# A change to a kernel

A Trainium2 kernel in raw Bass for eight cores. Each change is traced through the code before it is run; then its result is given, and at the end why.

## The inputs

From the reference program:

~~~python
kernel_name = 'mk_sandwich_d1_jaxref_1024_9f6f2f'
~~~

The reference program's inputs, by name, type and shape, before any split over the cores:

~~~text
L0_attn_x: float32 [8, 2048, 1024]
L0_attn_ln1_w: float32 [1024]
L0_attn_ln1_b: float32 [1024]
L0_attn_Wqk: float32 [256, 1024]
L0_attn_bqk: float32 [256]
L0_attn_Wv: float32 [2048, 1024]
L0_attn_bv: float32 [2048]
L0_attn_Wg: float32 [2048, 1024]
L0_attn_bg: float32 [2048]
L0_attn_Wo: float32 [1024, 2048]
L0_attn_bo: float32 [1024]
L0_attn_ln2_w: float32 [1024]
L0_attn_ln2_b: float32 [1024]
L0_attn_gamma: float32 [4, 256]
L0_attn_beta: float32 [4, 256]
L0_attn_pos_emb: float32 [65]
L0_ffn_W_fc: float32 [4096, 1024]
L0_ffn_b_fc: float32 [4096]
L0_ffn_A_fc: float32 [16, 1024]
L0_ffn_B_fc: float32 [4096, 16]
L0_ffn_W_proj: float32 [1024, 4096]
L0_ffn_b_proj: float32 [1024]
L0_ffn_A_proj: float32 [16, 4096]
L0_ffn_B_proj: float32 [1024, 16]
~~~

## The kernel

This version passes the check below. Parts that the changes do not touch are left out, as marked.

~~~python
import math
import numpy as np
import concourse.bass as bass
import concourse.mybir as mybir
# ... lines 5 to 10 stand in the diff
NCORES = 8
T = 2048
D = 1024
DQK = 256
E = 2048
FF = 4096
G = 64
NT = T // 128
ND = D // 128
NF = FF // 128
EPS = 1e-5
PI = math.pi
INV2PI = 1.0 / (2.0 * PI)
# ... lines 24 to 29 stand in the diff
def proj_after(o1):
    return o1 >= 4 and o1 % 3 != 0
NP1 = sum(proj_after(o) for o in range(NF))
class Count:
    def __init__(self):
        self.n = 0
    def up(self):
        self.n += 1
        return 1
def build_nc():
    nc = bass.Bass("TRN2", target_bir_lowering=False)
    dr = lambda name, shape, dt, kind: nc.dram_tensor(name, shape, dt, kind=kind).ap()
    x_h = dr("x", [T, D], F32, "ExternalInput")
    wqk_h = dr("wqk", [128, 8 * DQK], F32, "ExternalInput")
    wv_h = dr("wv", [4, 128, 8 * 512], F32, "ExternalInput")
# ... lines 45 to 47 left out
    wpj_h = dr("wpj", [NF, 128, D], F32, "ExternalInput")
    afc_h = dr("afc", [128, 8 * 32], F32, "ExternalInput")
# ... lines 50 to 69 stand in the diff
    KB = 1024
    RU = 16512
    RW = RU + 64 * KB
    RY = RW + 64 * KB
    RX = RY + 32 * KB
# ... lines 75 to 80 left out
    TAB = at("TAB", 32768, BF16, RU)
    ZX = at("ZX", 32768, BF16, RU)
    ANG = at("ANG", 16384, F32, RU)
    TABv = TAB[:, :].rearrange("p (k s c) -> p k s c", k=4, s=16)
    ANGv = ANG[:, :].rearrange("p (k s c) -> p k s c", k=4, s=8)
    TURN = ANGv[:, :, 2, :]
    RND = ANGv[:, :, 3, :]
# ... lines 88 to 91 left out
    def zx_at(t):
        i = t % 8
        o = ((i // 2) * 16 + 11 + 2 * (i % 2)) * 512
        return ZX[:, o:o + 1024]
    V = at("V", 8192, BF16, RW)
    WA = at("WA", 4096, BF16, RW + 16 * KB)
    WC = at("WC", 4096, BF16, RW + 24 * KB)
    LKT = at("LKT", 4096, BF16, RW + 32 * KB)
    WB = at("WB", 4096, BF16, RW + 40 * KB)
    LQ = at("LQ", 4096, BF16, RW + 48 * KB)
# ... lines 102 to 124 left out
    def y_at(h, c, lo, n):
        o = (h * 8 + c) * 1024 + lo
        return Y[:, o:o + n]
    QK = at("QK", 2 * 1024, BF16, RX)
    UB = at("UB", 2 * 1024, BF16, RX + 4 * KB)
    LKF = at("LKF", 1024, BF16, RX + 8 * KB)
    QQ = at("QQ", 1024, BF16, RX + 10 * KB)
    QKK = at("QKK", 1024, BF16, RX + 12 * KB)
# ... lines 133 to 137 left out
    def stg_at(n):
        return STG[:, (n % 4) * 1024:(n % 4 + 1) * 1024]
    pos = [RC]
    def const(name, cols, dt):
        size = cols * (4 if dt == F32 else 2)
        t = at(name, cols, dt, pos[0])
        pos[0] += (size + 31) // 32 * 32
        return t
    LN2W = const("LN2W", D, BF16)
    LN2B = const("LN2B", D, BF16)
    T1 = const("T1", 1024, BF16)
# ... lines 149 to 164 stand in the diff
    EPSC = const("EPSC", 1, F32)
    E16 = const("E16", 1, F32)
    NE16 = const("NE16", 1, F32)
    PSC = const("PSC", 1, F32)
    ST6 = const("ST6", 4 * 12, F32)
    MV = const("MV", 2 * 8, F32)
    VR = const("VR", 2 * 4, F32)
# ... lines 172 to 177 stand in the diff
    QS2 = const("QS2", 8, F32)
# ... lines 179 to 181 left out
    def bank(b):
        return PP[b // 2][:, (b % 2) * 512:(b % 2 + 1) * 512]
    sm = nc.alloc_semaphore
    ld_s = sm("ld_consts")
# ... lines 186 to 190 left out
    stg_s = [sm("staged%d" % i) for i in range(4)]
    wqk_s = sm("ld_wqk")
    wv_s = [sm("ld_wv%d" % i) for i in range(4)]
    wg_s = [sm("ld_wg%d" % i) for i in range(4)]
# ... lines 195 to 197 left out
    st_s = [sm("x2_stored%d" % i) for i in range(3)]
# ... lines 199 to 204 stand in the diff
    vmm_s = sm("v_mm")
    gmm_s = sm("gate_mm")
    lktmm_s = sm("lkT_mm")
    scmm_s = sm("score_mm")
# ... lines 209 to 214 left out
    t2mm_s = sm("lora2_mm")
# ... lines 216 to 221 stand in the diff
    vev_s = sm("v_out")
    gev_s = sm("gate_out")
# ... lines 224 to 228 left out
    y2ev_s = sm("y2T_out")
# ... lines 230 to 232 left out
    bpj_s = sm("bpj_scaled")
# ... lines 234 to 239 stand in the diff
    rope_s = sm("rope_done")
    lkev_s = sm("lkT_out")
    att_s = sm("att_done")
# ... lines 243 to 250 left out
    with nc.Block() as block:
        @block.sync
        def _(sp):
# ... lines 254 to 287 left out
            for n in range(4, len(order)):
# ... lines 289 to 291 left out
                src = wfc_h[i % NF] if kind == "f" else wpj_h[PORD[i]]
                sp.dma_start(out=stg_at(n), in_=src
# ... lines 294 to 299 stand in the diff
            g.memset(HPI[:, :], PI_LO / 2).then_inc(ms_s, 1)
            g.memset(EPSC[:, :], EPS).then_inc(ms_s, 1)
            for r in range(4):
# ... lines 303 to 314 stand in the diff
            g.dma_start(out=BFCT[:, :], in_=bfct_h).then_inc(lor_s, 16)
            g.wait_ge(vmm_s, 16)
            g.dma_start(out=WA[:, :], in_=wv_h[1]).then_inc(wv_s[1], 16)
            g.wait_ge(gmm_s, 16)
            g.dma_start(out=WB[:, :], in_=wg_h[2]).then_inc(wg_s[2], 16)
            g.wait_ge(att_s, 4)
            g.dma_start(out=WOX[:, 0:4096], in_=wo_h[0]).then_inc(wo_s, 16)
            g.dma_start(out=WOX[:, 4096:8192], in_=wo_h[1]).then_inc(wo_s, 16)
            g.wait_ge(gmm_s, 32)
            g.dma_start(out=WC[:, :], in_=wv_h[2]).then_inc(wv_s[2], 16)
# ... lines 325 to 369 left out
        def _(pe):
# ... lines 371 to 377 stand in the diff
                    for tt in range(4):
# ... lines 379 to 385 stand in the diff
                pe.wait_ge(lkev_s, 2 * r + 1)
                for p in range(4):
                    for c2 in range(2):
                        m = pe.matmul(bank(6)[:, p * 128:(p + 1) * 128],
                                      QKK[:, c2 * 512 + p * 128:
                                          c2 * 512 + (p + 1) * 128],
                                      QQ[:, c2 * 512 + p * 128:
                                         c2 * 512 + (p + 1) * 128],
                                      start=c2 == 0, stop=c2 == 1)
                m.then_inc(scmm_s, 1)
            def v_chunk(gr, k):
# ... lines 397 to 401 left out
                for pr in range(2):
# ... lines 403 to 413 left out
                    for q in range(2):
                        tt = 2 * pr + q
                        for c in range(ND):
                            m = pe.matmul(
                                bank(tt),
                                y_at(k // 2, c, (k % 2) * 512 + tt * 128, 128),
# ... lines 420 to 442 stand in the diff
                    pe.wait_ge(lkev_s, 8)
# ... lines 444 to 451 left out
            def attend(gr, k):
                for e in range(4):
# ... lines 454 to 468 left out
                    for p in range(4):
                        t = 4 * k + p
                        m = pe.matmul(ps[:, p * 128:(p + 1) * 128],
                                      V[:, t * 512 + e * 128:
                                        t * 512 + (e + 1) * 128],
# ... lines 474 to 499 stand in the diff
                for qc in range(2):
                    if k:
                        pe.wait_ge(gev_s, 4 * (k - 1) + 3 + qc)
                    for c in range(ND):
                        m = pe.matmul(bank(4 + qc),
                                      WQK[:, c * 256 + qc * 128:
                                          c * 256 + (qc + 1) * 128],
# ... lines 507 to 525 stand in the diff
                linkv(gr)
# ... lines 527 to 533 left out
            def z2_transpose(u):
                pe.wait_ge(z2ev_s, u + 1)
                if u:
                    pe.wait_ge(y2ev_s, u)
                for c in range(ND):
# ... lines 539 to 545 stand in the diff
                    for c in range(ND):
# ... lines 547 to 612 left out
            for t in range(NT):
# ... lines 614 to 626 left out
                for ei in range(16):
                    lhs = u_at(t // 4, ei)[:, (t % 4) * 128:(t % 4 + 1) * 128]
                    for nh in range(2):
                        m = pe.matmul(ps[:, nh * 512:(nh + 1) * 512], lhs,
# ... lines 631 to 649 stand in the diff
            for i in range(NF):
# ... lines 651 to 685 left out
                ffn2_end(ps, i)
# ... lines 687 to 702 stand in the diff
                if n >= 2:
                    a.wait_ge(rope_s, n - 1)
                if j == 0:
                    a.wait_ge(qkev_s, 2 * r + 2)
                for c2 in range(2):
                    q = (r % 2) * 1024 + c2 * 512
                    o = (n % 2) * 1024 + c2 * 512
                    a.activation(out=UB[:, o:o + 512], in_=QK[:, q:q + 512],
                                 func=ident,
                                 bias=BETT[:, 4 * c2 + hidx:4 * c2 + hidx + 1],
                                 scale=GAMT[:, 4 * c2 + hidx:
                                            4 * c2 + hidx + 1]
                                 ).then_inc(ub_s, 1)
            def v_out(gr, k):
                for tt in range(4):
                    n = 16 * gr + 4 * k + tt
                    a.wait_ge(vmm_s, n + 1)
                    t = 4 * k + tt
                    a.activation(out=V[:, t * 512:(t + 1) * 512],
                                 in_=bank(tt), func=AF.Silu
                                 ).then_inc(vev_s, 1)
            def gate_out(gr, k, e0, e1):
                for e in range(e0, e1):
                    n = 16 * gr + 4 * k + e
                    a.wait_ge(gmm_s, n + 1)
                    ei = 4 * gr + e
# ... lines 729 to 783 stand in the diff
                for m2 in range(2):
# ... lines 785 to 791 left out
                if gr < 2:
                    if gr == 0:
                        a.wait_ge(rope_s, 16)
                    for k in range(4):
                        gate_out(gr + 2, k, 0, 4)
            def ln_step(i):
# ... lines 798 to 807 stand in the diff
                                 bias=LB[:, o:o + 1], scale=LA[:, o:o + 1]
                                 ).then_inc(zev_s, 1)
                if 1 <= i <= NT:
                    u = i - 1
                    a.activation(out=OL[:, :],
                                 in_=ZT[:, (u % 2) * 1024:(u % 2 + 1) * 1024],
                                 func=ident, bias=LB[:, o + 1:o + 2],
                                 scale=LA[:, o + 1:o + 2]).then_inc(olnev_s, 1)
# ... lines 816 to 823 left out
            def y2_out(u):
                a.wait_ge(y2mm_s, u + 1)
                o = (u // 8) * 8192
                y3 = Y[:, o:o + 8192].rearrange("p (c k) -> p c k", c=8)
                a.activation(out=y3[:, :, (u % 8) * 128:(u % 8 + 1) * 128],
                             in_=PP[3][:, :].rearrange("p (c k) -> p c k", c=8),
                             func=ident).then_inc(y2ev_s, 1)
            def h_out(h, o1):
                n = h * NF + o1
                a.wait_ge(fmm_s, n + 1)
                ps = PP[(o1 + 1) % 3 if h == 0 else o1 % 3]
                a.activation(out=H[:, o1 * 1024:(o1 + 1) * 1024],
                             in_=ps[:, :], func=AF.Gelu,
                             bias=BFCC[:, o1:o1 + 1], scale=QS[:, 3:4]
                             ).then_inc(hev_s, 1)
            def lora1_out(h):
                a.wait_ge(t1mm_s, h + 1)
                a.activation(out=T1[:, :], in_=PP[3][:, :], func=ident,
                             scale=QS[:, 5:6]).then_inc(t1ev_s, 1)
            def lora2_out(h):
                a.wait_ge(t2mm_s, h + 1)
                a.activation(out=T2P[:, :], in_=PP[3][:, :], func=ident,
                             bias=E16[:, :], scale=QS2[:, 5:6]
# ... lines 847 to 856 stand in the diff
                             in_=ps[:, :], func=ident, bias=LB[:, o:o + 1],
# ... lines 858 to 879 stand in the diff
            a.activation(out=BPJ[:, :], in_=BPJF[:, :], func=ident,
                         scale=PSC[:, :]).then_inc(bpj_s, 1)
# ... lines 882 to 892 left out
        def _(v):
# ... lines 894 to 896 left out
            def stats(lo, hi, st, mv):
                v.bn_stats(out=ST6[:, st * 12:st * 12 + 6], in_=lo
                           ).then_inc(dv, k_dv.up())
                v.bn_stats(out=ST6[:, st * 12 + 6:st * 12 + 12], in_=hi
                           ).then_inc(dv, k_dv.up())
                v.wait_ge(dv, k_dv.n)
                v.bn_aggr(out=mv, in_=ST6[:, st * 12:st * 12 + 12]
                          ).then_inc(dv, k_dv.up())
            def stage_wait():
                n = staged[0]
# ... lines 907 to 920 stand in the diff
                v.tensor_scalar(out=VR[:, o:o + 4], in0=mv3[:, :, 1],
                                scalar1=1.0 + EPS, scalar2=EPS * EPS,
# ... lines 923 to 943 stand in the diff
                v.wait_ge(freq_s, 1)
                v.tensor_scalar(out=TURN, in0=RND, scalar1=FREQ[:, 0:1],
                                scalar2=INV2PI, op0=OP.mult, op1=OP.mult
                                ).then_inc(dv, k_dv.up())
                v.wait_ge(dv, k_dv.n)
                v.tensor_scalar(out=RND, in0=TURN, scalar1=MAGIC,
                                scalar2=MAGIC, op0=OP.add, op1=OP.subtract
                                ).then_inc(dv, k_dv.up())
                v.wait_ge(dv, k_dv.n)
                v.tensor_tensor(out=TURN, in0=TURN, in1=RND, op=OP.subtract
                                ).then_inc(tabr_s, 1)
                v.wait_ge(tabr_s, 1)
                v.scalar_tensor_tensor(out=RND, in0=TURN, scalar=0.25,
                                       in1=TURN, op0=OP.is_ge,
                                       op1=OP.subtract).then_inc(tabr_s, 1)
            def rope(r, j, d0, d1):
                n = 4 * r + j
                ub = UB[:, (n % 2) * 1024:(n % 2 + 1) * 1024].rearrange(
                    "p (c k) -> p c k", c=2)
                v.wait_ge(ub_s, 2 * n + 2)
                v.wait_ge(rope_s, n)
                v.tensor_mul(out=M1, in0=ub, in1=TABv[:, r, 8:10, :]
                             ).then_inc(dv, k_dv.up())
                v.tensor_mul(out=M2, in0=ub, in1=TABv[:, r, 9:11, :]
                             ).then_inc(dv, k_dv.up())
                v.wait_ge(dv, k_dv.n)
                v.tensor_sub(out=d0, in0=M1[:, 0, :], in1=M1[:, 1, :]
                             ).then_inc(dv, k_dv.up())
                v.tensor_add(out=d1, in0=M2[:, 0, :], in1=M2[:, 1, :]
                             ).then_inc(rope_s, 1)
# ... lines 974 to 1003 stand in the diff
                    ).then_inc(dv, k_dv.up())
# ... lines 1005 to 1008 left out
                ).then_inc(dv, k_dv.up())
# ... lines 1010 to 1059 left out
            def quantise(qsl, dst, done_s):
# ... lines 1061 to 1065 left out
                v.tensor_single_scalar(out=dst, in_=w, scalar=MAGIC,
                                       op=OP.subtract).then_inc(done_s, 1)
# ... lines 1068 to 1071 left out
            def quant_pj(i):
                if i == 12:
                    v.wait_ge(womm_s, NT)
                    v.wait_ge(y2mm_s, NT)
# ... lines 1076 to 1095 stand in the diff
                    "p (t s) -> p t s", s=2)
# ... lines 1097 to 1113 left out
                if i >= 2:
# ... lines 1115 to 1119 left out
                                 ).then_inc(x2_s, 1)
# ... lines 1121 to 1127 stand in the diff
                v.wait_ge(f2mm_s, t + 1)
                stats(ps[:, 0:512], ps[:, 512:1024], 0, mv)
                v.wait_ge(dv, k_dv.n)
                v.scalar_tensor_tensor(
                    out=VR[:, o:o + 1], in0=mv[:, 1:2], scalar=QS2[:, 4:5],
                    in1=EPSC[:, :], op0=OP.mult, op1=OP.add
                ).then_inc(dv, k_dv.up())
# ... lines 1135 to 1141 stand in the diff
                v.wait_ge(dv, k_dv.n)
# ... lines 1143 to 1145 left out
                ).then_inc(lnb_s, 1)
            def final_add(t):
                ou = OUT[:, (t % 2) * 1024:(t % 2 + 1) * 1024]
                v.wait_ge(ofin_s, t + 1)
                v.wait_ge(x2l_s[t % 2], 16 * (t // 2 + 1))
# ... lines 1151 to 1173 stand in the diff
# ... lines 1174 to 1183 left out
            for i in range(17):
                ln_step(i)
                if i == 1:
                    scales(1, QS2)
                    v.scalar_tensor_tensor(
                        out=PSC[:, :], in0=E16[:, :], scalar=QS2[:, 2:3],
                        in1=NE16[:, :], op0=OP.mult, op1=OP.add
                    ).then_inc(qs_s, 1)
# ... lines 1192 to 1202 stand in the diff
                quant_fc(NF + o1)
# ... lines 1204 to 1212 left out
def _prep_inputs(inputs):
    import ml_dtypes
    bf = ml_dtypes.bfloat16
    f32 = np.float32
    ct = lambda a: np.ascontiguousarray(np.asarray(a), dtype=f32)
    col = lambda a, n: ct(np.asarray(a).reshape(n, 128).T)
    def by_group(w):
        wt = np.asarray(w).T.reshape(8, 128, 4, 512)
        return ct(wt.transpose(2, 1, 0, 3).reshape(4, 128, 4096))
# ... lines 1222 to 1227 stand in the diff
    afc = np.zeros((8, 128, 32), f32)
# ... lines 1229 to 1238 left out
    common = {
# ... lines 1240 to 1245 left out
        "afc": ct(afc.transpose(1, 0, 2).reshape(128, 256)),
# ... lines 1247 to 1270 stand in the diff
def kernel(**inputs):
# ... lines 1272 to 1276 left out
~~~

## The check

Each version is built for the chip and then run in the instruction-level simulator with its race detector on. The run must end, and the outputs must be finite and agree with the reference within bounds. A version can fail by a data race, a semaphore race, a deadlock, NaN or inf, wrong values, a read of memory that it has not written, or a refusal by the build. The simulator fills memory that was never written with NaN and refuses most reads of bytes that still belong to an earlier tile.

## Change 1, to the kernel above

~~~diff
--- before.py
+++ after.py
@@ -5,6 +5,7 @@
 from concourse.bass_utils import run_bass_kernel_spmd
 F32 = mybir.dt.float32
 BF16 = mybir.dt.bfloat16
+I32 = mybir.dt.int32
 AX = mybir.AxisListType.X
 AF = mybir.ActivationFunctionType
 OP = mybir.AluOpType
@@ -24,6 +25,7 @@
 PI_LO = float(np.nextafter(np.float32(np.pi), np.float32(0.0)))
 LORA_SCALING = 2.0
 MAGIC = float(1.5 * 2 ** 23)
+RSQRT_BITS = float(0x5f3759df)
 PORD = list(range(16, 20)) + list(range(24, 32)) + list(range(16)) + \
     list(range(20, 24))
 HEAD_ORDER = (3, 0, 2, 1)
@@ -50,20 +52,12 @@
     bfct_h = dr("bfct", [128, 2048], F32, "ExternalInput")
     apj_h = dr("apj", [128, NF * 32], F32, "ExternalInput")
     bpj_h = dr("bpj", [128, D], F32, "ExternalInput")
-    bqk_h = dr("bqk", [128, 2], F32, "ExternalInput")
     bv_h = dr("bv", [2, 1024], F32, "ExternalInput")
-    bg_h = dr("bg", [128, 16], F32, "ExternalInput")
     bo_h = dr("bo", [1, D], F32, "ExternalInput")
-    bfc_h = dr("bfc", [128, NF], F32, "ExternalInput")
-    ln1w_h = dr("ln1w", [128, ND], F32, "ExternalInput")
-    ln1b_h = dr("ln1b", [128, ND], F32, "ExternalInput")
+    cols_h = dr("cols", [128, 146], F32, "ExternalInput")
     ln2w_h = dr("ln2wr", [128, D], F32, "ExternalInput")
     ln2b_h = dr("ln2br", [128, D], F32, "ExternalInput")
-    gam_h = dr("gam", [128, 8], F32, "ExternalInput")
-    bet_h = dr("bet", [128, 8], F32, "ExternalInput")
-    posb_h = dr("posb", [128, G], F32, "ExternalInput")
-    ident_h = dr("identb", [128, 128], BF16, "ExternalInput")
-    ones_h = dr("onesb", [128, 128], BF16, "ExternalInput")
+    ident_h = dr("identb", [128, 256], BF16, "ExternalInput")
     out_h = dr("out", [T, D], F32, "ExternalOutput")
     scr_q = nc.dram_tensor("scr_q", [2, 128], F32, kind="Internal").ap()
     x2_scr = nc.dram_tensor("scr_x2", [T, D], BF16, kind="Internal").ap()
@@ -149,16 +143,18 @@
     BRW = const("BRW", 1024, BF16)
     BFCT = const("BFCT", 2048, BF16)
     AFC = const("AFC", 256, BF16)
-    IDENT = const("IDENT", 128, BF16)
-    ONES = const("ONES", 128, BF16)
-    BIAS64 = const("BIAS64", G, F32)
-    GAMT = const("GAMT", 8, F32)
-    BETT = const("BETT", 8, F32)
-    BQK = const("BQK", 2, F32)
-    BGC = const("BGC", 16, F32)
-    BFCC = const("BFCC", NF, F32)
-    LN1W = const("LN1W", ND, F32)
-    LN1B = const("LN1B", ND, F32)
+    IDON = const("IDON", 256, BF16)
+    IDENT = IDON[:, 0:128]
+    ONES = IDON[:, 128:256]
+    COLS = const("COLS", 146, F32)
+    LN1W = COLS[:, 0:8]
+    LN1B = COLS[:, 8:16]
+    GAMT = COLS[:, 16:24]
+    BETT = COLS[:, 24:32]
+    BQK = COLS[:, 32:34]
+    BGC = COLS[:, 34:50]
+    BFCC = COLS[:, 50:82]
+    BIAS64 = COLS[:, 82:146]
     PIDX = const("PIDX", 1, F32)
     FREQ = const("FREQ", 1, F32)
     HPI = const("HPI", 1, F32)
@@ -172,6 +168,11 @@
     RV = const("RV", 2 * 4, F32)
     LA = const("LA", 2 * 4, F32)
     LB = const("LB", 2 * 4, F32)
+    NM = const("NM", 2 * 4, F32)
+    RY0 = const("RY0", 2 * 4, F32)
+    RT = const("RT", 2 * 4, F32)
+    RYI = RY0.bitcast(I32)
+    VRI = VR.bitcast(I32)
     MXP = const("MXP", 64, F32)
     MXC = const("MXC", 2, F32)
     QS = const("QS", 8, F32)
@@ -199,6 +200,8 @@
     x2l_s = [sm("x2_tile0"), sm("x2_tile1")]
     ot_s = [sm("out_stored0"), sm("out_stored1")]
     idx_s = sm("iotas")
+    pv = sm("pool_step")
+    rs_s = sm("rsqrt_done")
     ms_s = sm("memsets")
     yTmm_s = sm("yT_mm")
     qkmm_s = sm("qk_mm")
@@ -216,6 +219,7 @@
     f2mm_s = sm("ffn2_mm")
     freq_s = sm("freqs")
     lns_s = sm("ln_sqrt")
+    ab_s = sm("ln_bias")
     yev_s = sm("yT_out")
     tab_s = sm("sincos")
     qkev_s = sm("qk_out")
@@ -234,6 +238,7 @@
     ofin_s = sm("ffn_ln_out")
     dv = sm("dve_step")
     tabr_s = sm("angles")
+    guess_s = sm("rsqrt_guess")
     lnv_s = sm("ln_var")
     lnb_s = sm("ln_coefs")
     zdone_s = sm("z_tile")
@@ -294,6 +299,31 @@
                              ).then_inc(stg_s[n % 4], 16)
         @block.gpsimd
         def _(g):
+            k_pv = Count()
+            def rsqrt(k):
+                o = (k % 2) * 4
+                y = RY0[:, o:o + 4]
+                r = RT[:, o:o + 4]
+                g.wait_ge(guess_s, k + 1)
+                for it in range(3):
+                    if it:
+                        g.wait_ge(pv, k_pv.n)
+                    g.tensor_tensor(out=r, in0=y, in1=y, op=OP.mult
+                                    ).then_inc(pv, k_pv.up())
+                    g.wait_ge(pv, k_pv.n)
+                    g.tensor_tensor(out=r, in0=r, in1=VR[:, o:o + 4],
+                                    op=OP.mult).then_inc(pv, k_pv.up())
+                    g.wait_ge(pv, k_pv.n)
+                    g.tensor_scalar(out=r, in0=r, scalar1=-0.5, scalar2=1.5,
+                                    op0=OP.mult, op1=OP.add
+                                    ).then_inc(pv, k_pv.up())
+                    g.wait_ge(pv, k_pv.n)
+                    if it < 2:
+                        g.tensor_tensor(out=y, in0=y, in1=r, op=OP.mult
+                                        ).then_inc(pv, k_pv.up())
+                    else:
+                        g.tensor_tensor(out=RV[:, o:o + 4], in0=y, in1=r,
+                                        op=OP.mult).then_inc(rs_s, 1)
             g.iota(PIDX[:, :], [[1, 1]], channel_multiplier=1,
                    allow_small_or_imprecise_dtypes=True).then_inc(idx_s, 1)
             g.dma_start(out=WQK[:, :], in_=wqk_h).then_inc(wqk_s, 16)
@@ -303,12 +333,18 @@
                 g.dma_start(out=BRW[32 * r:32 * r + 1, :],
                             in_=bv_h[r // 2:r // 2 + 1, :]
                             ).then_inc(brw_s, 16)
-            g.dma_start(out=WA[:, :], in_=wv_h[0]).then_inc(wv_s[0], 16)
             g.iota(RND, [[512, 4], [1, 512]], channel_multiplier=0,
                    allow_small_or_imprecise_dtypes=True).then_inc(idx_s, 1)
             g.memset(ATT[:, :], 0.0).then_inc(ms_s, 1)
+            g.wait_ge(stg_s[2], 16)
+            g.dma_start(out=WA[:, :], in_=wv_h[0]).then_inc(wv_s[0], 16)
+            rsqrt(0)
+            g.wait_ge(stg_s[2], 32)
             g.dma_start(out=WB[:, :], in_=wg_h[0]).then_inc(wg_s[0], 16)
+            rsqrt(1)
+            rsqrt(2)
             g.dma_start(out=WC[:, :], in_=wg_h[1]).then_inc(wg_s[1], 16)
+            rsqrt(3)
             g.dma_start(out=LN2W[:, :], in_=ln2w_h).then_inc(ln2_s, 16)
             g.dma_start(out=LN2B[:, :], in_=ln2b_h).then_inc(ln2_s, 16)
             g.dma_start(out=AFC[:, :], in_=afc_h).then_inc(lor_s, 16)
@@ -371,7 +407,9 @@
             def lk_transpose(r):
                 pe.wait_ge(rope_s, 4 * r + 1)
                 for c2 in range(2):
-                    if c2 == 0:
+                    if r < 3:
+                        pe.wait_ge(yev_s, 8 * r + 15 + c2)
+                    elif c2 == 0:
                         pe.wait_ge(att_s, r)
                     else:
                         pe.wait_ge(lkev_s, 2 * r)
@@ -379,7 +417,7 @@
                         m = pe.matmul(bank(6 + c2)[:, tt * 128:(tt + 1) * 128],
                                       LKF[:, c2 * 512 + tt * 128:
                                           c2 * 512 + (tt + 1) * 128],
-                                      IDENT[:, :], start=True, stop=True)
+                                      IDENT, start=True, stop=True)
                     m.then_inc(lktmm_s, 1)
             def scores(r):
                 pe.wait_ge(rope_s, 4 * r + 3)
@@ -420,23 +458,25 @@
                                 w[:, c * 512:(c + 1) * 512],
                                 start=False, stop=c == ND - 1)
                         m.then_inc(vmm_s, 1)
+            def gate_item(gr, k, e):
+                w = (WB, WC, WB, WA)[gr]
+                if k == 0 and e == 0:
+                    pe.wait_ge(wg_s[gr], 16)
+                ng = 16 * gr + 4 * k + e
+                if gr == 0 and e < 2:
+                    pe.wait_ge(qkev_s, 2 * k + e + 1)
+                else:
+                    pe.wait_ge(gev_s, ng - 1)
+                for c in range(ND):
+                    m = pe.matmul(
+                        bank(4 + ng % 2),
+                        w[:, c * 512 + e * 128:c * 512 + (e + 1) * 128],
+                        y_at(k // 2, c, (k % 2) * 512, 512),
+                        start=c == 0, stop=c == ND - 1)
+                m.then_inc(gmm_s, 1)
             def gate_chunk(gr, k):
-                w = (WB, WC, WB, WA)[gr]
-                if k == 0:
-                    pe.wait_ge(wg_s[gr], 16)
                 for e in range(4):
-                    ng = 16 * gr + 4 * k + e
-                    if gr == 0 and e < 2:
-                        pe.wait_ge(qkev_s, 2 * k + e + 1)
-                    else:
-                        pe.wait_ge(gev_s, ng - 1)
-                    for c in range(ND):
-                        m = pe.matmul(
-                            bank(4 + ng % 2),
-                            w[:, c * 512 + e * 128:c * 512 + (e + 1) * 128],
-                            y_at(k // 2, c, (k % 2) * 512, 512),
-                            start=c == 0, stop=c == ND - 1)
-                    m.then_inc(gmm_s, 1)
+                    gate_item(gr, k, e)
             def linkv(gr):
                 pe.wait_ge(vev_s, 16 * (gr + 1))
                 if gr == 0:
@@ -474,26 +514,24 @@
                                       ATT[:, t * 128:(t + 1) * 128],
                                       start=False, stop=p == 3)
                     m.then_inc(pamm_s, 1)
-            pe.wait_ge(ld_s, 160)
-            pe.wait_ge(ms_s, 3)
-            for k in range(4):
-                pe.wait_ge(zdone_s, 4 * k + 4)
-                done = (0, 1, 2, 2)[k]
-                for c in range(ND):
-                    if c >= 2:
-                        pe.wait_ge(yev_s, 8 * k + c - 1)
-                    elif c == 0 and k:
-                        pe.wait_ge(att_s, done)
-                        pe.wait_ge(yev_s, 8 * k - 1)
-                    elif k:
-                        pe.wait_ge(lkev_s, 2 * done)
-                        pe.wait_ge(yev_s, 8 * k)
-                    for tt in range(4):
-                        m = pe.matmul(
-                            bank(6 + c % 2)[:, tt * 128:(tt + 1) * 128],
-                            zx_at(4 * k + tt)[:, c * 128:(c + 1) * 128],
-                            IDENT[:, :], start=True, stop=True)
-                    m.then_inc(yTmm_s, 1)
+            def y_transpose(k, c):
+                if c >= 2:
+                    pe.wait_ge(yev_s, 8 * k + c - 1)
+                elif c == 0:
+                    pe.wait_ge(zdone_s, 4 * k + 4)
+                    if k >= 2:
+                        pe.wait_ge(att_s, k - 1)
+                elif k >= 2:
+                    pe.wait_ge(lkev_s, 2 * k - 2)
+                if k == 1 and c < 2:
+                    pe.wait_ge(yev_s, 7 + c)
+                for tt in range(4):
+                    m = pe.matmul(
+                        bank(6 + c % 2)[:, tt * 128:(tt + 1) * 128],
+                        zx_at(4 * k + tt)[:, c * 128:(c + 1) * 128],
+                        IDENT, start=True, stop=True)
+                m.then_inc(yTmm_s, 1)
+            def qk_chunk(k):
                 pe.wait_ge(yev_s, 8 * k + 8)
                 if k == 0:
                     pe.wait_ge(wqk_s, 16)
@@ -507,19 +545,28 @@
                                       y_at(k // 2, c, (k % 2) * 512, 512),
                                       start=c == 0, stop=c == ND - 1)
                     m.then_inc(qkmm_s, 1)
-                if k == 0:
+            pe.wait_ge(ld_s, 32)
+            pe.wait_ge(ms_s, 3)
+            for c in range(ND):
+                y_transpose(0, c)
+            for k in range(4):
+                if k:
+                    lk_transpose(k - 1)
+                qk_chunk(k)
+                if k:
+                    scores(k - 1)
+                else:
                     pe.wait_ge(brw_s, 64)
                 v_chunk(0, k)
-                if k < 2:
-                    lk_transpose(k)
-                    scores(k)
-                gate_chunk(0, k)
-            lk_transpose(2)
-            scores(2)
+                for e in range(4):
+                    gate_item(0, k, e)
+                    if k < 3:
+                        for c in (((), (0, 1), (2, 3, 4), (5, 6, 7))[e]):
+                            y_transpose(k + 1, c)
+            lk_transpose(3)
             gate_chunk(1, 0)
+            scores(3)
             gate_chunk(1, 1)
-            lk_transpose(3)
-            scores(3)
             gate_chunk(1, 2)
             gate_chunk(1, 3)
             for gr in range(4):
@@ -539,7 +586,7 @@
                     m = pe.matmul(PP[3][:, c * 128:(c + 1) * 128],
                                   Z2[:, (u % 2) * 1024 + c * 128:
                                      (u % 2) * 1024 + (c + 1) * 128],
-                                  IDENT[:, :], start=True, stop=True)
+                                  IDENT, start=True, stop=True)
                 m.then_inc(y2mm_s, 1)
             def lora1(h):
                 for nh in range(2):
@@ -631,19 +678,19 @@
                                       wo_at(ei)[:, nh * 512:(nh + 1) * 512],
                                       start=False, stop=ei == 15)
                 m.then_inc(womm_s, 1)
-                if t >= 3:
-                    if t == 3:
+                if t >= 4:
+                    if t == 4:
                         pe.wait_ge(gt_s, 64)
-                    z2_transpose(t - 3)
+                    z2_transpose(t - 4)
             pe.wait_ge(lor_s, 32)
-            pe.wait_ge(y2ev_s, 13)
+            pe.wait_ge(y2ev_s, 12)
             lora1(0)
             for o1 in range(NF):
                 ffn1(0, o1)
-                if o1 in (1, 3, 5):
-                    if o1 == 1:
+                if o1 in (0, 3, 5, 7):
+                    if o1 == 0:
                         pe.wait_ge(t1ev_s, 1)
-                    z2_transpose(13 + o1 // 2)
+                    z2_transpose(12 + o1 // 2)
             pe.wait_ge(late_s, 32)
             pe.wait_ge(y2ev_s, 16)
             lora2(0)
@@ -687,16 +734,14 @@
         @block.scalar
         def _(a):
             ident = AF.Identity
-            for dst, src in ((IDENT, ident_h), (LN1W, ln1w_h), (LN1B, ln1b_h),
-                             (ONES, ones_h), (BQK, bqk_h), (GAMT, gam_h),
-                             (BETT, bet_h), (BIAS64, posb_h), (BGC, bg_h),
-                             (BFCC, bfc_h)):
-                a.dma_start(out=dst[:, :], in_=src).then_inc(ld_s, 16)
+            k_ab = Count()
+            a.dma_start(out=IDON[:, :], in_=ident_h).then_inc(ld_s, 16)
+            a.dma_start(out=COLS[:, :], in_=cols_h).then_inc(ld_s, 16)
             a.wait_ge(idx_s, 1)
             a.activation(out=FREQ[:, :], in_=PIDX[:, :], func=AF.Exp,
                          scale=-math.log(10000.0) / 128.0
                          ).then_inc(freq_s, 1)
-            a.wait_ge(ld_s, 160)
+            a.wait_ge(ld_s, 32)
             def head(r, j):
                 hidx = HEAD_ORDER[j]
                 n = 4 * r + j
@@ -729,55 +774,54 @@
                     a.activation(out=u_at(k, ei), in_=bank(4 + n % 2),
                                  func=AF.Silu, bias=BGC[:, ei:ei + 1]
                                  ).then_inc(gev_s, 1)
-            for k in range(4):
-                par = k % 2
-                a.wait_ge(lnv_s, k + 1)
-                a.activation(out=LA[:, par * 4:par * 4 + 4],
-                             in_=RV[:, par * 4:par * 4 + 4], func=AF.Sqrt
-                             ).then_inc(lns_s, 1)
-                for c in range(ND):
-                    a.wait_ge(yTmm_s, 8 * k + c + 1)
-                    a.activation(out=y_at(k // 2, c, (k % 2) * 512, 512),
-                                 in_=bank(6 + c % 2), func=ident,
-                                 bias=LN1B[:, c:c + 1],
-                                 scale=LN1W[:, c:c + 1]).then_inc(yev_s, 1)
-                if k == 0:
-                    a.wait_ge(tabr_s, 1)
-                    a.wait_ge(ms_s, 2)
-                    a.activation(out=TABv[:, :, 9, :], in_=TURN, func=AF.Sin,
-                                 scale=2 * PI_LO).then_inc(tab_s, 1)
-                    a.wait_ge(tabr_s, 2)
-                    for s in (8, 10):
-                        a.activation(out=TABv[:, :, s, :], in_=RND,
-                                     func=AF.Sin, bias=HPI[:, :],
-                                     scale=-2 * PI_LO).then_inc(tab_s, 1)
+            def y_out(k, c):
+                a.wait_ge(yTmm_s, 8 * k + c + 1)
+                a.activation(out=y_at(k // 2, c, (k % 2) * 512, 512),
+                             in_=bank(6 + c % 2), func=ident,
+                             bias=LN1B[:, c:c + 1], scale=LN1W[:, c:c + 1]
+                             ).then_inc(yev_s, 1)
+            def qk_out(k):
                 for qc in range(2):
                     a.wait_ge(qkmm_s, 2 * k + qc + 1)
-                    a.activation(out=QK[:, par * 1024 + qc * 512:
-                                        par * 1024 + (qc + 1) * 512],
-                                 in_=bank(4 + qc), func=AF.Silu,
-                                 bias=BQK[:, qc:qc + 1]).then_inc(qkev_s, 1)
-                if k < 2:
-                    head(k, 0)
-                    head(k, 1)
-                    v_out(0, k)
+                    q = (k % 2) * 1024 + qc * 512
+                    a.activation(out=QK[:, q:q + 512], in_=bank(4 + qc),
+                                 func=AF.Silu, bias=BQK[:, qc:qc + 1]
+                                 ).then_inc(qkev_s, 1)
+            for c in range(ND):
+                y_out(0, c)
+            a.wait_ge(tabr_s, 1)
+            a.wait_ge(ms_s, 2)
+            a.activation(out=TABv[:, :, 9, :], in_=TURN, func=AF.Sin,
+                         scale=2 * PI_LO).then_inc(tab_s, 1)
+            a.wait_ge(tabr_s, 2)
+            for sl in (8, 10):
+                a.activation(out=TABv[:, :, sl, :], in_=RND, func=AF.Sin,
+                             bias=HPI[:, :], scale=-2 * PI_LO
+                             ).then_inc(tab_s, 1)
+            for k in range(4):
+                qk_out(k)
+                head(k, 0)
+                head(k, 1)
+                v_out(0, k)
+                if k < 3:
+                    gate_out(0, k, 0, 2)
+                    y_out(k + 1, 0)
                     head(k, 2)
+                    y_out(k + 1, 1)
+                    gate_out(0, k, 2, 3)
+                    for c in (2, 3, 4):
+                        y_out(k + 1, c)
+                    gate_out(0, k, 3, 4)
+                    for c in (5, 6, 7):
+                        y_out(k + 1, c)
                     head(k, 3)
+                else:
                     gate_out(0, k, 0, 4)
-                elif k == 2:
-                    v_out(0, k)
-                    gate_out(0, k, 0, 4)
-                else:
-                    head(2, 0)
-                    head(2, 1)
-                    v_out(0, k)
-                    head(2, 2)
-                    gate_out(0, k, 0, 2)
-                    head(2, 3)
-                    gate_out(0, k, 2, 4)
-            for j in range(4):
-                head(3, j)
-                gate_out(1, j // 2, 2 * (j % 2), 2 * (j % 2) + 2)
+                    head(k, 2)
+                    gate_out(1, 0, 0, 2)
+                    head(k, 3)
+                    gate_out(1, 0, 2, 4)
+            gate_out(1, 1, 0, 4)
             gate_out(1, 2, 0, 4)
             gate_out(1, 3, 0, 4)
             for gr in range(4):
@@ -798,10 +842,16 @@
                 o = (i % 2) * 4
                 lo = 0 if i < NT else i - NT + 1
                 hi = min(i + 1, 3)
-                a.wait_ge(lnv_s, 4 + i + 1)
+                a.wait_ge(lnv_s, i + 1)
                 a.activation(out=LA[:, o + lo:o + hi], in_=RV[:, o + lo:o + hi],
                              func=AF.Sqrt).then_inc(lns_s, 1)
-                a.wait_ge(lnb_s, 4 + i + 1)
+                a.wait_ge(lns_s, i + 1)
+                for j in range(lo, hi):
+                    a.activation(out=LB[:, o + j:o + j + 1],
+                                 in_=NM[:, o + j:o + j + 1], func=ident,
+                                 scale=LA[:, o + j:o + j + 1]
+                                 ).then_inc(ab_s, k_ab.up())
+                a.wait_ge(ab_s, k_ab.n)
                 if i < NT:
                     a.activation(out=ZT[:, (i % 2) * 1024:(i % 2 + 1) * 1024],
                                  in_=PP[i % 3][:, :], func=ident,
@@ -847,10 +897,10 @@
                              ).then_inc(t2ev_s, 1)
             def final_out(t, ps):
                 o = (t % 2) * 4
-                a.wait_ge(lnv_s, 22 + t + 1)
+                a.wait_ge(lnv_s, 18 + t + 1)
                 a.activation(out=LA[:, o + 3:o + 4], in_=RV[:, o:o + 1],
                              func=AF.Sqrt).then_inc(lns_s, 1)
-                a.wait_ge(lnb_s, 22 + t + 1)
+                a.wait_ge(lnb_s, t + 1)
                 if t >= 2:
                     a.wait_ge(ot_s[t % 2], 16 * (t // 2))
                 a.activation(out=OUT[:, (t % 2) * 1024:(t % 2 + 1) * 1024],
@@ -858,22 +908,25 @@
                              scale=LA[:, o:o + 1]).then_inc(ofin_s, 1)
             for i in range(NT):
                 ln_step(i)
-                if i >= 3:
-                    y2_out(i - 3)
+                if i >= 4:
+                    y2_out(i - 4)
             a.wait_ge(qs_s, 1)
             lora1_out(0)
             ln_step(16)
             h_out(0, 0)
+            y2_out(12)
             h_out(0, 1)
-            y2_out(13)
             ln_step(17)
             h_out(0, 2)
             h_out(0, 3)
-            y2_out(14)
+            y2_out(13)
             h_out(0, 4)
             h_out(0, 5)
+            y2_out(14)
+            h_out(0, 6)
+            h_out(0, 7)
             y2_out(15)
-            for o1 in range(6, NF):
+            for o1 in range(8, NF):
                 h_out(0, o1)
             a.wait_ge(qs_s, 3)
             a.wait_ge(late_s, 32)
@@ -907,14 +960,12 @@
                 staged[0] += 1
                 v.wait_ge(stg_s[n % 4], 16 * (n // 4 + 1))
                 return stg_at(n)
-            def ln_in(k):
+            def x_stats(k):
                 par = k % 2
                 mv3 = MV[:, par * 8:par * 8 + 8].rearrange(
                     "p (t s) -> p t s", s=2)
-                tiles = []
                 for tt in range(4):
                     x = stage_wait()
-                    tiles.append(x)
                     stats(x[:, 0:512], x[:, 512:1024], tt, mv3[:, tt, :])
                 o = par * 4
                 v.wait_ge(dv, k_dv.n)
@@ -923,21 +974,21 @@
                                 op0=OP.mult, op1=OP.add
                                 ).then_inc(dv, k_dv.up())
                 v.wait_ge(dv, k_dv.n)
-                v.reciprocal(out=RV[:, o:o + 4], in_=VR[:, o:o + 4]
-                             ).then_inc(lnv_s, 1)
-                v.wait_ge(lns_s, k + 1)
-                v.scalar_tensor_tensor(
-                    out=LB[:, o:o + 4], in0=mv3[:, :, 0], scalar=-1.0,
-                    in1=LA[:, o:o + 4], op0=OP.mult, op1=OP.mult
-                ).then_inc(lnb_s, 1)
-                v.wait_ge(lnb_s, k + 1)
+                v.tensor_scalar(out=RYI[:, o:o + 4], in0=VRI[:, o:o + 4],
+                                scalar1=-0.5, scalar2=RSQRT_BITS, op0=OP.mult,
+                                op1=OP.add).then_inc(guess_s, 1)
+            def x_norm(k):
+                par = k % 2
+                o = par * 4
+                v.wait_ge(rs_s, k + 1)
+                if k >= 2:
+                    v.wait_ge(yTmm_s, 8 * (k - 1))
                 for tt in range(4):
-                    if k >= 2 and tt == 0:
-                        v.wait_ge(yTmm_s, 8 * (k - 1))
-                    v.tensor_scalar(out=zx_at(4 * k + tt), in0=tiles[tt],
-                                    scalar1=LA[:, o + tt:o + tt + 1],
-                                    scalar2=LB[:, o + tt:o + tt + 1],
-                                    op0=OP.mult, op1=OP.add
+                    m = MV[:, par * 8 + 2 * tt:par * 8 + 2 * tt + 1]
+                    v.tensor_scalar(out=zx_at(4 * k + tt),
+                                    in0=stg_at(4 * k + tt), scalar1=m,
+                                    scalar2=RV[:, o + tt:o + tt + 1],
+                                    op0=OP.subtract, op1=OP.mult
                                     ).then_inc(zdone_s, 1)
             def tables():
                 v.wait_ge(idx_s, 2)
@@ -974,30 +1025,36 @@
             LKT3 = LKT[:, :].rearrange("p (t k) -> p t k", t=NT)
             pc3 = bank(6).rearrange("p (c k) -> p c k", c=4)
             sq3 = SQ[:, :].rearrange("p (c k) -> p c k", c=4)
-            def rotate(r):
-                if r == 0:
+            def rotate(r, j):
+                if r == 0 and j == 0:
                     v.wait_ge(tab_s, 3)
+                if j == 0:
+                    if r:
+                        v.wait_ge(lktmm_s, 2 * r)
+                    rope(r, 0, LKF[:, 0:512], LKF[:, 512:1024])
+                elif j == 1:
+                    if r:
+                        v.wait_ge(scmm_s, r)
+                    rope(r, 1, QQ[:, 0:512], QQ[:, 512:1024])
+                elif j == 2:
+                    rope(r, 2, QKK[:, 0:512], QKK[:, 512:1024])
                 else:
-                    v.wait_ge(lktmm_s, 2 * r)
-                rope(r, 0, LKF[:, 0:512], LKF[:, 512:1024])
-                if r:
-                    v.wait_ge(scmm_s, r)
-                rope(r, 1, QQ[:, 0:512], QQ[:, 512:1024])
-                rope(r, 2, QKK[:, 0:512], QKK[:, 512:1024])
-                rope(r, 3, LQ[:, r * 512:(r + 1) * 512],
-                     LQ[:, T + r * 512:T + (r + 1) * 512])
+                    rope(r, 3, LQ[:, r * 512:(r + 1) * 512],
+                         LQ[:, T + r * 512:T + (r + 1) * 512])
+            def lk_out(r):
                 for c2 in range(2):
                     v.wait_ge(lktmm_s, 2 * r + c2 + 1)
                     v.tensor_copy(
                         out=LKT3[:, 4 * r:4 * r + 4, c2 * 128:(c2 + 1) * 128],
                         in_=bank(6 + c2).rearrange("p (t k) -> p t k", t=4)
                     ).then_inc(lkev_s, 1)
+            def attention(r):
                 v.wait_ge(scmm_s, r + 1)
                 at3 = ATT[:, r * 512:(r + 1) * 512].rearrange(
                     "p (c k) -> p c k", c=4)
                 for hf in range(2):
                     q = slice(64 * hf, 64 * hf + 64)
-                    b3 = BIAS64[q, :].unsqueeze(1).broadcast_to([64, 4, 64])
+                    b3 = COLS[q, 82:146].unsqueeze(1).broadcast_to([64, 4, 64])
                     v.scalar_tensor_tensor(
                         out=sq3[q, :, :], in0=pc3[q, :, 64 * hf:64 * hf + 64],
                         scalar=1.0 / G, in1=b3, op0=OP.mult, op1=OP.add
@@ -1076,20 +1133,18 @@
                     for b in range(3):
                         v.wait_ge(st_s[b], 16 * len(range(b, NT, 3)))
                 quantise(QS2, wpj_at(PORD[i]), q2_s)
-            def ln_small(i, n, o, lo, hi, mv3):
+            def ln_small(o, lo, hi, mv3):
                 v.wait_ge(dv, k_dv.n)
                 v.tensor_scalar(out=VR[:, o + lo:o + hi],
                                 in0=mv3[:, lo:hi, 1], scalar1=1.0, scalar2=EPS,
                                 op0=OP.mult, op1=OP.add
                                 ).then_inc(dv, k_dv.up())
+                v.tensor_single_scalar(out=NM[:, o + lo:o + hi],
+                                       in_=mv3[:, lo:hi, 0], scalar=-1.0,
+                                       op=OP.mult).then_inc(dv, k_dv.up())
                 v.wait_ge(dv, k_dv.n)
                 v.reciprocal(out=RV[:, o + lo:o + hi], in_=VR[:, o + lo:o + hi]
                              ).then_inc(lnv_s, 1)
-                v.wait_ge(lns_s, n)
-                v.scalar_tensor_tensor(
-                    out=LB[:, o + lo:o + hi], in0=mv3[:, lo:hi, 0],
-                    scalar=-1.0, in1=LA[:, o + lo:o + hi], op0=OP.mult,
-                    op1=OP.mult).then_inc(lnb_s, 1)
             def ln_step(i):
                 par = i % 2
                 mv3 = MV[:, par * 8:par * 8 + 8].rearrange(
@@ -1121,7 +1176,7 @@
                     v.wait_ge(x2_s, u + 1)
                     stats(xb[:, 0:512], xb[:, 512:1024], 2, mv3[:, 2, :])
                 lo = 0 if i < NT else i - NT + 1
-                ln_small(i, 4 + i + 1, par * 4, lo, min(i + 1, 3), mv3)
+                ln_small(par * 4, lo, min(i + 1, 3), mv3)
             def final(t, ps):
                 o = (t % 2) * 4
                 mv = MV[:, (t % 2) * 8:(t % 2) * 8 + 2]
@@ -1135,7 +1190,7 @@
                 v.wait_ge(dv, k_dv.n)
                 v.reciprocal(out=RV[:, o:o + 1], in_=VR[:, o:o + 1]
                              ).then_inc(lnv_s, 1)
-                v.wait_ge(lns_s, 22 + t + 1)
+                v.wait_ge(lns_s, 18 + t + 1)
                 v.tensor_tensor(out=LA[:, o:o + 1], in0=LA[:, o + 3:o + 4],
                                 in1=QS2[:, 3:4], op=OP.mult
                                 ).then_inc(dv, k_dv.up())
@@ -1151,23 +1206,31 @@
                 v.tensor_add(out=ou, in0=ou,
                              in1=X2T[:, (t % 2) * 1024:(t % 2 + 1) * 1024]
                              ).then_inc(out_s, 1)
+            x_stats(0)
+            x_norm(0)
+            v.wait_ge(ld_s, 32)
+            v.wait_ge(ms_s, 3)
+            tables()
+            v.tensor_single_scalar(out=E16[:, :], in_=PIDX[:, :], scalar=16.0,
+                                   op=OP.is_equal).then_inc(dv, k_dv.up())
+            v.wait_ge(dv, k_dv.n)
+            v.tensor_scalar(out=NE16[:, :], in0=E16[:, :], scalar1=-1.0,
+                            scalar2=1.0, op0=OP.mult, op1=OP.add
+                            ).then_inc(dv, k_dv.up())
             for k in range(4):
-                ln_in(k)
-                if k == 0:
-                    tables()
-                    v.tensor_single_scalar(out=E16[:, :], in_=PIDX[:, :],
-                                           scalar=16.0, op=OP.is_equal
-                                           ).then_inc(dv, k_dv.up())
-                    v.wait_ge(dv, k_dv.n)
-                    v.tensor_scalar(out=NE16[:, :], in0=E16[:, :],
-                                    scalar1=-1.0, scalar2=1.0, op0=OP.mult,
-                                    op1=OP.add).then_inc(dv, k_dv.up())
-                    v.wait_ge(ld_s, 160)
-                    v.wait_ge(ms_s, 3)
-                if k < 2:
-                    rotate(k)
-            rotate(2)
-            rotate(3)
+                if k:
+                    lk_out(k - 1)
+                if k < 3:
+                    x_stats(k + 1)
+                if k:
+                    attention(k - 1)
+                rotate(k, 0)
+                if k < 3:
+                    x_norm(k + 1)
+                for j in range(1, 4):
+                    rotate(k, j)
+            lk_out(3)
+            attention(3)
             maxes(6)
             for gr in range(3):
                 for k in range(4):
@@ -1192,11 +1255,11 @@
             n_pj = 0
             for o1 in range(4, NF):
                 quant_fc(o1)
+                if o1 == 4:
+                    ln_step(17)
                 if proj_after(o1):
                     quant_pj(n_pj)
                     n_pj += 1
-                if o1 == 5:
-                    ln_step(17)
             for i in range(n_pj, NF):
                 quant_pj(i)
             for o1 in range(4):
@@ -1222,6 +1285,10 @@
     idx = np.arange(G)
     dist = np.clip(np.abs(idx[:, None] - idx[None, :]), 0, 32)
     posb = np.asarray(inputs["L0_attn_pos_emb"])[dist]
+    gam = np.asarray(inputs["L0_attn_gamma"]).reshape(4, 2, 128)
+    gam = gam.transpose(2, 1, 0).reshape(128, 8)
+    bet = np.asarray(inputs["L0_attn_beta"]).reshape(4, 2, 128)
+    bet = bet.transpose(2, 1, 0).reshape(128, 8)
     wqk = np.asarray(inputs["L0_attn_Wqk"]).T.reshape(8, 128, 256)
     wo = np.asarray(inputs["L0_attn_Wo"]).T.reshape(4, 4, 128, D)
     wfc = np.asarray(inputs["L0_ffn_W_fc"]).reshape(NF, 128, 8, 128)
@@ -1247,24 +1314,19 @@
         "bfct": bfct,
         "apj": ct(apj.transpose(1, 0, 2).reshape(128, NF * 32)),
         "bpj": bpj,
-        "bqk": col(inputs["L0_attn_bqk"], 2),
         "bv": ct(np.asarray(inputs["L0_attn_bv"]).reshape(2, 1024)),
-        "bg": col(inputs["L0_attn_bg"], 16),
         "bo": ct(np.asarray(inputs["L0_attn_bo"]).reshape(1, D)),
-        "bfc": col(inputs["L0_ffn_b_fc"], NF),
-        "ln1w": col(inputs["L0_attn_ln1_w"], ND),
-        "ln1b": col(inputs["L0_attn_ln1_b"], ND),
+        "cols": ct(np.concatenate([
+            col(inputs["L0_attn_ln1_w"], ND), col(inputs["L0_attn_ln1_b"], ND),
+            gam, bet, col(inputs["L0_attn_bqk"], 2),
+            col(inputs["L0_attn_bg"], 16), col(inputs["L0_ffn_b_fc"], NF),
+            np.concatenate([posb, posb], axis=0)], axis=1)),
         "ln2wr": ct(np.broadcast_to(np.asarray(inputs["L0_attn_ln2_w"]),
                                     (128, D))),
         "ln2br": ct(np.broadcast_to(np.asarray(inputs["L0_attn_ln2_b"]),
                                     (128, D))),
-        "gam": ct(np.asarray(inputs["L0_attn_gamma"]).reshape(4, 2, 128)
-                  .transpose(2, 1, 0).reshape(128, 8)),
-        "bet": ct(np.asarray(inputs["L0_attn_beta"]).reshape(4, 2, 128)
-                  .transpose(2, 1, 0).reshape(128, 8)),
-        "posb": ct(np.concatenate([posb, posb], axis=0)),
-        "identb": np.eye(128, dtype=bf),
-        "onesb": np.ones((128, 128), dtype=bf),
+        "identb": np.concatenate([np.eye(128, dtype=bf),
+                                  np.ones((128, 128), dtype=bf)], axis=1),
     }
     x = np.ascontiguousarray(np.asarray(inputs["L0_attn_x"]), dtype=f32)
     return [dict(common, x=x[i]) for i in range(NCORES)]
~~~

### Trace

1. The diff, hunk by hunk.
- Adds `I32` and `RSQRT_BITS`.
- Ten constant inputs become `cols` [128,146] and `identb` [128,256]. `IDENT`, `ONES`, `LN1W` and the rest become slices of `IDON` and `COLS`.
- New `NM`, `RY0`, `RT`, views `RYI`, `VRI`, semaphores `pv`, `rs_s`, `ab_s`, `guess_s`.
- Pool gets `rsqrt(k)`. The WA and WB loads wait on `stg_s[2]`.
- PE: `y_transpose`, `qk_chunk` and `gate_item` are interleaved. `lk_transpose` has new waits on banks 6/7. z2 transposes move one step later.
- ACT: same interleave, `LB` computed on ACT, counts of `lnv_s`, `lns_s`, `lnb_s` shifted.
- DVE: `ln_in` splits into `x_stats` and `x_norm`, rotation is split, `ln_small` loses its wait, `ln_step(17)` moves.
- Host packing follows.

2. Constants. The columns are 8+8+8+8+2+16+32+64 = 146, and the slices 0:8, 8:16, 16:24, 24:32, 32:34, 34:50, 50:82, 82:146 match the concatenation order. The identity is in `IDON` 0:128 and the ones in 128:256. Two DMAs give `ld_s` 32, and ACT, PE and DVE all wait for 32. The old small constants took 608 bytes and COLS takes 584, padded to 608. Growth is three 32-byte tiles, 96 bytes; the limit cannot be formed from the printed lines.

3. Reciprocal root. DVE reads the bits of VR as int32, forms `-0.5*bits + 0x5f3759df` in fp32 and writes int32. For VR = 1.0 that is about 1064786399, a float a few percent below 1. The Trainium skill (vector engine) says integers are exact only below 2^24, so the rounding is about 64 in the bit pattern, harmless for a seed. Three steps `y*(1.5-0.5*y*y*VR)` reach fp32 level. The old LA was sqrt(1/VR), the same number; `(x-m)*RV` equals `x*LA - m*LA`. Values agree. `bitcast` on the handle cannot be settled from the printed code.

4. Does Pool read its own unfinished results? `r=y*y`, then `wait pv`; `r*VR`, wait; `tensor_scalar`, wait; `y*r`, and the next trip waits first. The last product raises `rs_s`. Every pair is separated, and none touches PSUM. Cross-core reads do not arise, as each lane uses its own partition.

5. Buffer reuse by parity. `x_stats(2)` rewrites VR, MV and RY0 of parity 0. `x_norm(0)` waited `rs_s` 1, so `rsqrt(0)` is complete. Can `rsqrt(2)` overwrite RV while `x_norm(0)` reads it? `guess_s` 3 follows tiles 8 to 11, whose staging slots were freed only by later `zdone_s` increments; the slot reload lines are left out, but DVE is also strict FIFO. Closed. MV is read in `x_norm` after the `dv` wait in `x_stats`.

6. Pool waits on `stg_s[2]`. Value 16 is tile 2, value 32 tile 6. Tile 6 needs `x_norm(0)`, hence `rs_s` 1, hence `rsqrt(0)`, which Pool issues before waiting for 32. Tile 10 needs `x_norm(1)`, hence `rsqrt(1)`, after that wait. Each wait is met by one increment and no cycle forms. WC is issued after `rsqrt(2)`, and its first use is `gate_chunk(1, 0)`, after chunk 3.

7. Banks 6/7 on PE.
- `y_transpose(1,0/1)` waits `yev_s` 7/8, the last users of banks 6 and 7.
- `lk_transpose(0)` waits 15/16, which are chunk 1's c=6,7.
- `scores(0)` waits `lkev_s` 1, so bank 6 is read out.
- `y_transpose(2,0)` waits `att_s` 1, so the scores are read, and c=1 waits `lkev_s` 2.
- For r=3, `att_s` 3 and `lkev_s` 6 apply.
No bank is rewritten before its reader ends.

8. Deadlock in chunk k=0. PE: gates 0,1, y(1,0..1), gate 2, y(1,2..4), gate 3, y(1,5..7). ACT: gates 0,1, y0, head 2, y1, gate 2, y2..4, gate 3, y5..7, head 3. PE y(1,3) needs `yev_s` 10, which ACT raises before gate 2. Gate 3 needs `gev_s` 2. `head(0,2)` needs `rope_s` 1, from `rotate(0,0)`, whose UB input comes from `head(0,0)`. `x_norm(1)` follows that rotation and needs only `rs_s` 2. No cycle.

9. Middle and last. k=1: DVE `lk_out(0)`, `x_stats(2)`, `attention(0)`, `rotate(1,0)`, `x_norm(2)`. PE `scores(0)` precedes `v_chunk(0,1)`, so attention is fed before PE needs chunk 2; `yTmm_s` 8 protects ZX of chunk 0. The latter follows `rotate(3,3)`, fed by `head(3,3)`, which ACT runs after two gate outputs of `gate_chunk(1,0)`, issued earlier on PE. It ends.

10. `ln_small` no longer waits `lns_s`. Can DVE rewrite NM or RV of parity 0 in step i+2 while ACT still reads step i? DVE step i+1 takes statistics of the ZT tile that ACT writes with `zev_s` at step i, after `ab_s`. The wait sits in left-out lines, but ZT is consumed there and it must order after that write. At i=16 the `olnev_s` dependency does the same. NM is finished before `lnv_s`, because a `dv` wait stands before `reciprocal`. ACT itself waits `lns_s` and `ab_s` before using LA and LB.

11. Counts. Eighteen ln steps give `lnv_s` and `lns_s` 18, so final uses 18+t+1. `lnb_s` is now raised only in `final`, so t+1. All three match.

12. z2 shift. t=4..15 covers u=0..11; o1=0,3,5,7 gives 12,13,14,15. ACT's `y2_out` order is 12 after h_out 0, 13 after 3, 14 after 5, 15 after 7. If Z2(u) waits for `y2mm_s` u-1, `ln_step(16)` needs transpose 12, which PE issues after `ffn1(0,0)` once `lora1_out(0)` is done; ACT does that first. `ln_step(17)` needs transpose 13 after `ffn1(0,3)`, whose PSUM pair needs only h_out(0,0). PE waits for `y2ev_s` 13, and `y2_out(12)` stands before `ln_step(17)`. Weights 0..3 are quantised before the `ln_step` loop, apparently in left-out lines, since the later loop starts at 4. No cycle.

13. Does `wo` at t=4 lose the cover of `gt_s` 64? PP[3] is first used after the moved wait. `ps` reuse at t=3 and 4 depends on ln outputs, which follow all DVE gating in queue order. That closes it, with the `ps` wait itself left out.

14. Weighing. No fault is found. The riskiest new access is the unguarded NM/RV rewrite, closed by the ZT and `zev_s` dependency behind `a.wait_ge(ab_s, k_ab.n)`. Remaining doubt lies in the `bitcast` views and unseen waits. The forecast is a pass.

Verdict before the run: it passes the check (chance of passing: 80 in 100).

### Result

The version passed the check. It also gave the right result on a Trainium2 chip.

## Why change 1 passed

A near version deadlocked:

~~~text
DeadlockException: Deadlock detected!
simulate(): machine quiescent with 5 timeline(s) still parked — deadlock:
  Core 0: ACT waits for PE, PE waits for ACT.
  Core 0: ACT is stuck at I-6733 (EventSemaphore, just before kernel.py:870): y2T_mm (Sem145) is 1 and must be >= 2. PE I-3138 (Matmult, kernel.py:586) would add 1, but comes 8 instructions after I-3130, where PE is stuck; 14 more instructions would add to it.
  Core 0: PE is stuck at I-3130 (EventSemaphore, just before kernel.py:586): y2T_out (Sem163) is 0 and must be >= 1. ACT I-6736 (Activation, kernel.py:878) would add 1, but comes 3 instructions after I-6733, where ACT is stuck; 15 more instructions would add to it.
[cut]
~~~

From that version to this one:

~~~diff
--- before.py
+++ after.py
@@ -679,17 +679,17 @@
                                       start=False, stop=ei == 15)
                 m.then_inc(womm_s, 1)
-                if t >= 5:
-                    if t == 5:
+                if t >= 4:
+                    if t == 4:
                         pe.wait_ge(gt_s, 64)
-                    z2_transpose(t - 5)
+                    z2_transpose(t - 4)
             pe.wait_ge(lor_s, 32)
-            pe.wait_ge(y2ev_s, 11)
+            pe.wait_ge(y2ev_s, 12)
             lora1(0)
             for o1 in range(NF):
                 ffn1(0, o1)
-                if o1 in (0, 1, 3, 5, 7):
+                if o1 in (0, 3, 5, 7):
                     if o1 == 0:
                         pe.wait_ge(t1ev_s, 1)
-                    z2_transpose(11 + (o1 + 1) // 2)
+                    z2_transpose(12 + o1 // 2)
             pe.wait_ge(late_s, 32)
             pe.wait_ge(y2ev_s, 16)
@@ -909,13 +909,12 @@
             for i in range(NT):
                 ln_step(i)
-                if i >= 5:
-                    y2_out(i - 5)
+                if i >= 4:
+                    y2_out(i - 4)
             a.wait_ge(qs_s, 1)
             lora1_out(0)
             ln_step(16)
             h_out(0, 0)
-            y2_out(11)
+            y2_out(12)
             h_out(0, 1)
-            y2_out(12)
             ln_step(17)
             h_out(0, 2)
~~~

The tightest place is the Z2 ring between ACT and PE. Z2 has two slots, `(u % 2) * 1024`. ACT's writer lines are left out, but the stuck wait implies that writing Z2(u) needs `y2mm_s` u-1. By `hi = min(i + 1, 3)`, Z2(i-2) is likely written in `ln_step(i)`.

With the near lag of 5, `ln_step(5)` writes Z2(3) and needs `y2mm_s` 2. That is `z2_transpose(1)`, which waits for `y2ev_s` 1. `y2_out(0)` raises it, but stands after `ln_step(5)`. This matches the message: `y2T_mm` is 1 and needs 2 at I-6733, `y2T_out` is 0 and needs 1 at I-3130, and I-6736 is three instructions behind ACT's wait.

The passing version has `if i >= 4: y2_out(i - 4)`, so `y2_out(0)` precedes `ln_step(5)`, and PE's `if t >= 4` matches it. In general Z2(u) needs `y2mm_s` u-1, that is `z2_transpose(u-2)`, which needs `y2_out(u-3)`; for Z2(i-1), written in `ln_step(i+1)`, this is `y2_out(i-4)`, which step i issues just before.

The tail holds too: transpose 12 at `o1` 0 serves `ln_step(16)`, and `y2_out(12)` precedes `ln_step(17)`, which needs transpose 13. The rule comes from the code and the message; the old lag of 3 had one step more.

The trace in hindsight. The forecast was right, but the closest margin was only half tested. Step 12 found the right rule, "If Z2(u) waits for `y2mm_s` u-1", and applied it to `ln_step(16)` and `ln_step(17)`. It did not run the loop at i=5, where one more step of lag deadlocks, and step 14 named NM/RV as the riskiest access instead. Steps 5, 10, 12 and 13 lean on left-out lines: staging reload, the ZT dependency, the Z2 and PSUM waits, `gt_s`. Step 3 left the `bitcast` views open; the pass and the right chip result settle that they build and give usable values.

To carry over. When a change delays the consumer of a two-slot buffer in an in-order engine loop, write the wait of the first slot reuse and check that the release it depends on is issued before it on the same engine, in the steady loop as well as in the tail.
